# A change to a kernel

A Trainium2 kernel in raw Bass. Each change is traced through the code before it is run; then its result is given, and at the end why.

## The inputs

From the reference program:

~~~python
kernel_name = 'mk_decoder_postln_d2_seqx_r2_1117a1'
~~~

The reference program's inputs, by name, type and shape:

~~~text
x: float32 [8, 100, 512]
ctx_1024: float32 [8, 722, 512]
mask_BxS2_ik0: int32 [8, 722]
L0_attn_lmlg: float32 [512]
L0_attn_theta: float32 [512]
L0_attn_last_conv_init: float32 [512]
L0_xattn_Wq: float32 [512, 512]
L0_xattn_bq: float32 [512]
L0_xattn_Wk: float32 [512, 512]
L0_xattn_bk: float32 [512]
L0_xattn_Wv: float32 [512, 512]
L0_xattn_bv: float32 [512]
L0_xattn_Wo: float32 [512, 512]
L0_xattn_bo: float32 [512]
L0_ffn_U1: float32 [512, 128]
L0_ffn_V1: float32 [128, 2048]
L0_ffn_b1: float32 [2048]
L0_ffn_U2: float32 [2048, 128]
L0_ffn_V2: float32 [128, 512]
L0_ffn_b2: float32 [512]
L1_attn_Wq: float32 [512, 512]
L1_attn_Wk: float32 [512, 512]
L1_attn_Wv: float32 [512, 512]
L1_attn_Wo: float32 [512, 512]
L1_attn_gn_weight: float32 [512]
L1_attn_gn_bias: float32 [512]
L1_xattn_Wq: float32 [512, 512]
L1_xattn_Wkv: float32 [512, 1024]
L1_xattn_Wproj: float32 [512, 512]
L1_xattn_bproj: float32 [512]
L1_ffn_w1_w: float32 [2048, 512]
L1_ffn_w1_s: float32 [2048]
L1_ffn_w2_w: float32 [2048, 512]
L1_ffn_w2_s: float32 [2048]
L1_ffn_h1_w: float32 [2048, 2048]
L1_ffn_h1_s: float32 [2048]
L1_ffn_h2_w: float32 [2048, 2048]
L1_ffn_h2_s: float32 [2048]
L1_ffn_w3_w: float32 [512, 2048]
L1_ffn_w3_s: float32 [512]
~~~

## The kernel

This version passes the check below. Parts that the changes do not touch are left out, as marked.

~~~python
import concourse.bass as bass
from concourse import mybir
from contextlib import ExitStack
from collections import namedtuple
NB, T, D = 8, 100, 512
KEYS = 722
H, HD = 16, 32
P = 128
C = D // P
TOK = NB * T
HALF = TOK // 2
G = H // C
FF = 2048
M = FF // P
EPS = 1e-5
SCALE = HD ** -0.5
BLK = 1024
# ... lines 18 to 21 left out
KC = 128
NKC = -(-KEYS // KC)
PK = NKC * KC
HK = NKC // 2
# ... lines 26 to 29 left out
RANK = 128
TAPS = NB + 1
COLUMNS = [("lmlg", C), ("theta", C), ("init", C), ("bq", C), ("bk", C), ("bv", C), ("gnw", C), ("gnb", C),
# ... lines 33 to 38 left out
BLOCKS = {}
_n = 0
for _name, _k in [("wk0", 2), ("wv0", 2), ("wq0", 2), ("wo0", 2), ("u1", 1), ("v1", 2), ("u2", 2), ("v2", 1),
                  ("rq", 2), ("rk", 2), ("rv", 2), ("ro", 2), ("wk1", 2), ("wv1", 2), ("wq1", 2), ("wo1", 2),
                  ("w12", M), ("h1", 2 * M), ("h2", 2 * M), ("w3", 2 * C)]:
    BLOCKS[_name] = _n
# ... lines 45 to 56 left out
FFN0_BLOCKS = [("u1", 0), ("v1", 0), ("v1", 1), ("u2", 0), ("u2", 1), ("v2", 0)]
# ... lines 58 to 60 left out
def decoder_kernel(nc, d):
    fp32, f32r, i32 = mybir.dt.float32, mybir.dt.float32r, mybir.dt.int32
    ACT, ALU, AX = mybir.ActivationFunctionType, mybir.AluOpType, mybir.AxisListType
    top = [-(-nc.sbuf_base // 64) * 64]
    LIMIT = nc.sbuf_usable_end
    def at(name, shape, dt):
        n = 4
        for x in shape[1:]:
            n *= x
        t = nc.alloc_sbuf_tensor_at(name, shape, dt, offset=top[0])
        top[0] += -(-n // 32) * 32
        assert top[0] <= LIMIT, (name, top[0], LIMIT)
        return t
    def pair(name, shape):
        return Pair(at(name + "_hi", shape, f32r), at(name + "_lo", shape, f32r))
    ctx = ExitStack()
# ... lines 77 to 83 stand in the diff
        cols = at("cols", [P, NCOL], fp32)
        y_at = top[0]
        y = at("y", [T, 2, D], fp32)
        stats = at("stats", [T, 2, 6], fp32)
        mv = at("mv", [T, 2, 2], fp32)
        veps = at("veps", [T, 2, 1], fp32)
        rstd = at("rstd", [T, 2, 1], fp32)
        mhalf = at("mhalf", [P, H], fp32)
        shared_end = top[0]
        xT = pair("xT", [P, C, TOK])
        resid_at = top[0]
        resid = at("resid", [T, 2, D], fp32)
        rows = at("rows", [T, D], fp32)
        phase_at = top[0]
        wkv_at = top[0]
# ... lines 99 to 106 left out
        top[0] = cT_at + 4 * C * KEYS
        ctx_late = at("ctx_late", [P, C, KEYS], fp32)
        top[0] = vv_at
        vv = at("vv", [P, NKC, H // 2, VB], f32r)
        kT_at = top[0]
        kst = at("kst", [P, 2, 2, KH], f32r)
        conv_at = top[0]
        top[0] = kT_at
        ctx_more = at("ctx_more", [P, 2, KEYS], fp32)
        top[0] = conv_at
        kS = at("kS", [P, 2, G, KEYS], f32r)
        qS = at("qS", [P, H, T], f32r)
        u_at = top[0]
        heads_sum = at("heads_sum", [STACK, H, T], fp32)
        nmx = at("nmx", [T, 2, 3], fp32)
        top[0] = u_at
# ... lines 123 to 136 stand in the diff
        top[0] = conv_at
        cin = at("cin", [P, C, TOK], fp32)
        small = lambda n, *s: at(n, [P, *s], fp32)
        e1, th, thn = small("e1", C), small("th", C), small("thn", C)
        kvec, turns, ang, dec, taps = (small(n, C, TAPS) for n in ("kvec", "turns", "ang", "dec", "taps"))
        past = small("past", C, NB)
        top[0] = shared_end
        acc = at("acc", [P, C, TOK], fp32)
        top[0] = wkv_at
        v1, u2 = pair("v1", [P, FF]), pair("u2", [P, M, RANK])
        assert top[0] <= wqo_at
        top[0] = cT_at
        u1, v2 = pair("u1", [P, C, RANK]), pair("v2", [P, D])
        f_p, f_q = pair("f_p", [P, TOK]), pair("f_q", [P, TOK])
        assert top[0] <= vv_at
        top[0] = vv_at
        f_act, f_g = at("f_act", [P, 4, HALF], fp32), pair("f_g", [P, 4, HALF])
        assert top[0] <= kT_at
        top[0] = wkv_at
# ... lines 156 to 158 left out
        top[0] = wqo_at
# ... lines 160 to 164 left out
        top[0] = cT_at
# ... lines 166 to 169 left out
        top[0] = vv_at
# ... lines 171 to 176 left out
        top[0] = kT_at
        rk, rv = pair("rk", [P, C, D]), pair("rv", [P, C, D])
        cosx, sinx = at("cosx", [P, 2, HALF], fp32), at("sinx", [P, 2, HALF], fp32)
        top[0] = shared_end
        h_act = at("h_act", [P, M, TOK], fp32)
        hid = pair("hid", [P, M, TOK])
        fw = pair("fw", [P, 2, BLK])
# ... lines 184 to 204 left out
        w_hi, w_split = sem("w_hi"), sem("w_split")
# ... lines 206 to 214 left out
        A = sems("att_", "ctx_in0 ctx_in1 more_in ctx_hi ctx_even ctx_odd k_mm k_hi k_lo kd_out0 kd_out1 ks_in0 ks_in1 ks_in2 ks_in3 v_mm v_hi v_lo "
                         "q_mm q_hi q_lo q_out0 q_out1 qs_in0 qs_in1 qs_in2 qs_in3 s_mm maxed nm_hi nm t_mm rows_set st_mm exped pt_hi pt_lo pv_mm "
                         "u_done sums r_done z_done x_done o_sum o_scaled o_biased o_hi o_lo resid_done mask_in mask_done "
                         "mask_out pads")
        F = sems("ffn0_", "p_mm p_hi p_lo h_mm h_act h_hi h_lo acc_mm q_hi q_lo")
        R = sems("ret_", "tables_in q_mm q_raw rot_mm cos sin rope zero kb_hi k_ready x_ready q_hi q_ready v_mm v_hi "
# ... lines 221 to 232 left out
        def block_parts(name, i, w):
            n = BLOCKS[name] + i
            tall = w.hi.shape[1] if len(w.hi.shape) == 3 else 1
            wide = min(BLK, w.hi.shape[-1] * tall)
            src = raw[:, n % 2, 0:wide]
            if len(w.hi.shape) == 2:
                sl = slice(wide * i, wide * (i + 1))
                return w.hi[:, sl], w.lo[:, sl], src
            k = wide // w.hi.shape[-1]
            sl = slice(k * i, k * (i + 1))
            return w.hi[:, sl, :], w.lo[:, sl, :], src.rearrange("p (a b) -> p a b", a=k)
# ... lines 244 to 250 left out
        FFN0_W = {"u1": u1, "v1": v1, "u2": u2, "v2": v2}
        def three(out, st, mv_, first, last, n=None):
            nc.tensor.matmul(out, st[0], mv_[0], start=first, stop=False)
            nc.tensor.matmul(out, st[0], mv_[1], start=False, stop=False)
            return nc.tensor.matmul(out, st[1], mv_[0], start=False, stop=last)
        def col(name, c):
            return cols[:, COL_AT[name] + c:COL_AT[name] + c + 1]
# ... lines 258 to 261 left out
        def _(sp):
            def blocks(name, k0, k):
                for i in range(k0, k0 + k):
                    n = BLOCKS[name] + i
                    wait(sp, w_split, n - 1)
# ... lines 267 to 272 left out
            def context_rest(L, b):
                wait_apart(sp, A.k_mm, 2 * C * (NB * L + b))
# ... lines 275 to 281 left out
                k0, kn = HALVES[i]
                wait_apart(sp, A.k_lo, 8 * (NB * L + b) + (2 * g + i + 1))
                sp.dma_start(k_dram[g % 2, :, :, k0:k0 + kn], kst[:, i, :, 0:kn].bitcast(fp32))\
                  .then_inc((A.kd_out0, A.kd_out1)[i], 16)
            def keys_in(L, b, t):
                B, g, j = b + NB * L, t // 2, 2 * (t % 2)
                wait_apart(sp, A.kd_out0, 16 * C * B + 16 * (g + 1))
                wait_apart(sp, A.kd_out1, 16 * C * B + 16 * (g + 1))
                wait_apart(sp, A.st_mm, H * B + 2 * t - 6)
                ks_in = (A.ks_in0, A.ks_in1, A.ks_in2, A.ks_in3)[t % 4]
                for r, x in enumerate((0, 1, 0)):
                    sp.dma_start(kS[HD * r:HD * (r + 1), g % 2, j:j + 2, :].bitcast(fp32),
                                 k_dram[g % 2, HD * j:HD * (j + 2), x, :].rearrange("(j p) n -> p j n", j=2))\
                      .then_inc(ks_in, 16)
                if L == 1:
# ... lines 297 to 308 stand in the diff
                    sp.dma_start(qS[HD * r:HD * (r + 1), G * g:G * (g + 1), :].bitcast(fp32),
                                 q_dram[x, :, g, bass.ds(b * T, T)].rearrange("(j p) t -> p j t", j=G))\
                      .then_inc((A.qs_in0, A.qs_in1, A.qs_in2, A.qs_in3)[g], 16)
            def attention_loads(L):
                def batch(b, last):
                    if not last:
                        context(L, b + 1)
                    keys_out(L, b, 2, 1)
                    keys_in(L, b, 4)
                    keys_out(L, b, 3, 0)
                    keys_in(L, b, 5)
                    if not last:
                        queries_in(L, b + 1, 0)
                    keys_out(L, b, 3, 1)
                    if not last:
                        context_rest(L, b + 1)
                    keys_in(L, b, 6)
                    keys_in(L, b, 7)
                    if not last:
                        queries_in(L, b + 1, 1)
                        queries_in(L, b + 1, 2)
                        keys_out(L, b + 1, 0, 0)
                        keys_out(L, b + 1, 0, 1)
                        keys_in(L, b + 1, 0)
                        keys_in(L, b + 1, 1)
                        keys_out(L, b + 1, 1, 0)
                        queries_in(L, b + 1, 3)
                        keys_out(L, b + 1, 1, 1)
                        keys_in(L, b + 1, 2)
                        keys_in(L, b + 1, 3)
                        keys_out(L, b + 1, 2, 0)
                def first():
                    keys_in(L, 0, 0)
# ... lines 342 to 355 stand in the diff
                    batch(b, False)
                batch(NB - 1, True)
            def row(n, k):
                sp.dma_start(rows[:, :], d[n][:, :].broadcast_to([T, D])).then_inc(rows_in, 16)
            sp.dma_start(cols[:, :], d["cols"]).then_inc(conv_in, 16)
            sp.dma_start(kvec[:, :, :], d["kvec"]).then_inc(conv_in, 16)
            blocks("wk0", 0, 2)
            context(0, 0)
            sp.dma_start(cin[:, :, :], d["xT"]).then_inc(x_in, 16)
            context_more()
            sp.dma_start(ident[:, :], d["ident"]).then_inc(consts_in, 16)
            row("bo", 0)
            sp.dma_start(mask_raw[:, :], d["mask"]).then_inc(A.mask_in, 16)
            blocks("wv0", 0, 2)
            blocks("wq0", 0, 2)
            sp.wait_ge(A.mask_done, 1)
            sp.dma_start(mask_dram[:, :], maskb[:, :]).then_inc(A.mask_out, 16)
            keys_out(0, 0, 0, 0)
            keys_out(0, 0, 0, 1)
# ... lines 375 to 381 stand in the diff
            row("b2", 1)
            for n, k in (("rk", 2), ("rv", 2)):
                blocks(n, 0, k)
            sp.wait_ge(F.h_mm, 2 * M)
            sp.wait_ge(F.acc_mm, 2 * M)
            for t, n in ((ctab, "cos"), (stab, "sin"), (rotm, "rotm"), (decay, "decay")):
                sp.dma_start(t[:], d[n]).then_inc(R.tables_in, 16)
            blocks("ro", 0, 2)
            sp.wait_ge(R.rope, R_UNITS)
            context(1, 0)
            context_more()
            sp.wait_ge(ffn0_resid, NB)
            row("bproj", 2)
            for n in ("wk1", "wv1", "wq1"):
                blocks(n, 0, 2)
# ... lines 397 to 401 left out
            sp.wait_ge(A.o_scaled, 2 * NB)
            with nc.sync.Fori(0, FFN_PAIRS) as i:
                for e in range(2):
                    sp.wait_ge(w_split, 2 * i + (BLOCKS["w12"] + e - 1))
# ... lines 406 to 412 left out
        def _(pool):
            def split_lo(name, i, w):
                n = BLOCKS[name] + i
                hi, lo, src = block_parts(name, i, w)
                pool.wait_ge(w_hi, n + 1)
                nc.gpsimd.tensor_tensor(lo, src, hi, ALU.subtract).then_inc(w_split, 1)
            def context_lo(L, b, c):
                wait_apart(pool, A.ctx_hi, 4 * (b + NB * L) + c + 1)
                nc.gpsimd.tensor_tensor(cT.lo[:, c, :], context_part(b, c), cT.hi[:, c, :], ALU.subtract)\
                  .then_inc((A.ctx_even, A.ctx_odd)[c % 2], 1)
            def probs_lo(L, b, h):
                wait_apart(pool, A.pt_hi, H * (b + NB * L) + h + 1)
                nc.gpsimd.tensor_tensor(pT[:, h % 4, :, T:2 * T], p[:, h % 2, :].rearrange("p (k t) -> p k t", k=NKC),
                                        pT[:, h % 4, :, 0:T], ALU.subtract).then_inc(A.pt_lo, 1)
            def low_values(L, b):
# ... lines 428 to 430 left out
                for j in range(G):
                    r = HD * (1 + j % 2)
                    wait_apart(pool, A.x_done, G * B + j)
                    nc.gpsimd.tensor_copy(lows[HD * j:HD * (j + 1), :, :], heads_sum[r:r + HD, j:H:G, :])                      .then_inc(A.x_done, 1)
                wait_apart(pool, A.x_done, G * B + G)
            def pads(n):
                nc.gpsimd.memset(vv[:, :, :, 2 * HD:3 * HD].bitcast(fp32), 1.0).then_inc(A.pads, 1)
                pool.wait_ge(A.pads, n + 1)
                nc.gpsimd.memset(kS[STACK:TROWS, :, :, :].bitcast(fp32), 1.0).then_inc(A.pads, 1)
                nc.gpsimd.memset(qS[STACK:TROWS, :, :].bitcast(fp32), 1.0).then_inc(A.pads, 1)
                pool.wait_ge(A.pads, n + 3)
            def root(n, s):
                wait_apart(pool, ln_mv, n + 1)
                nc.gpsimd.tensor_scalar(veps[:, s, :], mv[:, s, 1:2], EPS, None, ALU.add).then_inc(ln_eps, 1)
                wait_apart(pool, ln_eps, n + 1)
                nc.gpsimd.tensor_tensor(rstd[:, s, :], veps[:, s, :], mhalf[0:T, 0:1], ALU.pow).then_inc(ln_rstd, 1)
            def add_bias(L, b, s, n, done):
# ... lines 448 to 453 stand in the diff
                        probs_lo(L, b, 2 * t)
                        probs_lo(L, b, 2 * t + 1)
                        if t == 1 and not first:
                            root(base + b - 1, 0)
                        if t == 2:
# ... lines 459 to 464 stand in the diff
                with nc.gpsimd.Fori(1, NB - 1) as b:
                    batch(b, False)
# ... lines 467 to 474 stand in the diff
                split_lo("wk0", i, wk)
            for c in range(C):
                context_lo(0, 0, c)
            pool.wait_ge(A.mask_in, 16)
            nc.gpsimd.tensor_scalar(maskb[:, :], mask_raw[:, :], 0.0, MASKED, ALU.is_equal, ALU.mult)\
              .then_inc(A.mask_done, 1)
            for i in range(2):
                split_lo("wv0", i, wv)
            for i in range(2):
                split_lo("wq0", i, wqo)
            pool.wait_ge(small_ready, 1)
            for b in range(NB):
                root(LN_CONV + b, b % 2)
            pool.wait_ge(conv_done, C * (NB + 1))
# ... lines 489 to 492 left out
            for i in range(2):
                split_lo("wo0", i, wqo)
            attention(0, LN_ATT0)
            for n, w in (("rq", rqo), ("rk", rk), ("rv", rv)):
                for i in range(2):
                    split_lo(n, i, w)
# ... lines 499 to 506 left out
            def rope_sum(u):
# ... lines 508 to 510 left out
                nc.gpsimd.tensor_tensor(qk[u // (2 * C)][:, m, h * HALF:(h + 1) * HALF], cosx[:, u % 2, :],
                                        sinx[:, u % 2, :], ALU.add).then_inc(R.rope, 1)
# ... lines 513 to 524 left out
            for i in range(2):
                split_lo("ro", i, rqo)
            def keys_lo(b):
                wait_apart(pool, R.kb_hi, b + 1)
                nc.gpsimd.tensor_tensor(kb.lo[:, :, :], qk[1][:, :, bass.ds(b * T, T)], kb.hi[:, :, :], ALU.subtract)\
                  .then_inc(R.k_ready, 1)
            def retention_pool(b, prev=True, before=True, after=True):
                if prev:
# ... lines 533 to 535 left out
                    nc.gpsimd.tensor_scalar(geps[:, :], gsum2[:, :], 1.0 / HD, EPS, ALU.mult, ALU.add)\
# ... lines 537 to 550 left out
            for i in range(2):
                split_lo("wk1", i, wk)
            retention_pool(NB + 1, prev=False, after=False)
            for i in range(2):
                split_lo("wv1", i, wv)
            for i in range(2):
                split_lo("wq1", i, wqo)
            pool.wait_ge(ln_in, LN_RET + NB)
            pool.wait_ge(w_split, BLOCKS["wq1"] + 2)
            pads(5)
            for i in range(2):
                split_lo("wo1", i, wqo)
            attention(1, LN_ATT1)
            def ffn_lo(i):
                for e in range(2):
                    wait_apart(pool, w_hi, 2 * i + (BLOCKS["w12"] + e + 1))
                    nc.gpsimd.tensor_tensor(fw.lo[:, e, :], raw[:, e, :], fw.hi[:, e, :], ALU.subtract)\
                      .then_inc(w_split, 1)
# ... lines 569 to 574 left out
        def _(act):
# ... lines 576 to 580 left out
            def weights_hi(name, i, w):
                n = BLOCKS[name] + i
                hi, _, src = block_parts(name, i, w)
                act.wait_ge(raw_in[n % 2], 16 * (n // 2 + 1))
                nc.scalar.activation(hi, src, ACT.Copy).then_inc(w_hi, 1)
            def context_hi(L, b, c):
                B = b + NB * L
                act.wait_ge((A.ctx_in0, A.ctx_in1, A.more_in, A.more_in)[c], (16, 16, 32, 32)[c] * (B + 1))
                if c == 0:
                    wait(act, A.k_mm, 2 * C * B)
                nc.scalar.activation(cT.hi[:, c, :], context_part(b, c), ACT.Copy).then_inc(A.ctx_hi, 1)
            def queries_hi(L):
                for u in range(2 * C):
                    n = 2 * C * L + u
                    act.wait_ge(A.q_mm, n + 1)
                    if u >= 2:
# ... lines 597 to 603 stand in the diff
                n = 8 * (b + NB * L) + 2 * g + i
                k0, kn = HALVES[i]
                act.wait_ge(A.k_mm, n + 1)
                wait(act, (A.kd_out0, A.kd_out1)[i], 16 * (C * (b + NB * L) + g))
                dst = kst[:, i, 0, 0:kn]
                if L == 0:
                    nc.scalar.activation(dst, psJ[:, 0:kn], ACT.Identity, bias=col("bk", g)).then_inc(A.k_hi, 1)
                else:
                    nc.scalar.activation(dst, psJ[:, 0:kn], ACT.Copy).then_inc(A.k_hi, 1)
            def values_hi(L, b, j):
                B = b + NB * L
                act.wait_ge(A.v_mm, NKC * B + j + 1)
                if j == 0:
                    wait(act, A.pv_mm, PAIRS * B)
# ... lines 618 to 621 left out
            def attention(L):
# ... lines 623 to 640 left out
                def sums_and_high_values(b):
# ... lines 642 to 644 left out
                    for j in range(G):
                        r = 2 * HD * (1 - j % 2)
                        cp = nc.scalar.activation(rinv[HD * j:HD * (j + 1), :, :], heads_sum[r:r + HD, j:H:G, :], ACT.Copy)
# ... lines 648 to 652 left out
                def batch(b, last):
                    for t in range(PAIRS):
                        probs(b, 2 * t)
                        probs_hi(b, 2 * t)
                        if t in KEYS_AT:
                            keys_hi(L, b, *KEYS_AT[t])
                        if t in NEXT_KEYS_AT and not last:
                            keys_hi(L, b + 1, *NEXT_KEYS_AT[t])
                        if t in CONTEXT_AT:
                            if not last:
                                context_hi(L, b + 1, CONTEXT_AT[t][0])
                            probs(b, 2 * t + 1)
                            max_rows(b, t + 1)
                            probs_hi(b, 2 * t + 1)
                            if not last:
                                context_hi(L, b + 1, CONTEXT_AT[t][1])
                        else:
                            if t < PAIRS - 1:
# ... lines 671 to 676 stand in the diff
                        keys_hi(L, b + 1, 1, 1)
                    sums_and_high_values(b)
                    if not last:
                        values_hi(L, b + 1, 2)
                        values_hi(L, b + 1, 3)
                        keys_hi(L, b + 1, 2, 0)
                    act.wait_ge(A.o_biased if L == 0 else A.o_scaled, b + 1 + (NB if L else 0))
                    nc.scalar.activation(oT.hi[:, :, :], oraw[:, :, :], ACT.Copy).then_inc(A.o_hi, 1)
                    if not last:
                        values_hi(L, b + 1, 4)
                        max_rows(b + 1, 0)
                        values_hi(L, b + 1, 5)
                max_rows(0, 0)
                batch(0, False)
                with nc.scalar.Fori(1, NB - 1) as b:
# ... lines 692 to 695 left out
            for i in range(2):
                weights_hi("wk0", i, wk)
# ... lines 698 to 704 left out
            for i in range(2):
                weights_hi("wv0", i, wv)
            for i in range(2):
                keys_hi(0, 0, 0, i)
            for i in range(2):
                weights_hi("wq0", i, wqo)
            for j in range(NKC):
                values_hi(0, 0, j)
            for b in range(NB):
                act.wait_ge(ln_in, LN_CONV + b + 1)
                wait(act, ln_x, LN_CONV + b - 1)
                nc.scalar.activation(y[:, b % 2, :], ln_bank[b % 2][0:T, :], ACT.Copy).then_inc(ln_y, 1)
            for b in range(NB):
                transposed_hi(LN_CONV + b, b)
            for i in range(2):
                keys_hi(0, 0, 1, i)
            act.wait_ge(A.mask_out, 16)
            queries_hi(0)
            keys_hi(0, 0, 2, 0)
            act.wait_ge(A.q_mm, 2 * C)
            for i in range(2):
# ... lines 726 to 733 stand in the diff
            for b in range(NB):
                transposed_hi(LN_ATT0 + b, b)
            for i in range(2):
                weights_hi("rk", i, rk)
            for h in range(2):
                act.wait_ge(F.p_mm, h + 1)
                nc.scalar.activation(f_p.hi[:, h * HALF:(h + 1) * HALF], bank4[2 * h][:, 0:HALF], ACT.Copy)\
                  .then_inc(F.p_hi, 1)
            for u in range(2 * M):
                act.wait_ge(F.h_mm, u + 1)
                wait(act, F.h_lo, u - 3)
                nc.scalar.activation(f_act[:, u % 4, :], bank4b[u % 4][:, 0:HALF], ACT.Gelu_apprx_tanh,
                                     bias=col("b1", u // 2)).then_inc(F.h_act, 1)
                if u in (8, 16):
                    weights_hi("rv", u // 8 - 1, rv)
            for h in range(2):
                act.wait_ge(F.acc_mm, 2 * M - 1 + h)
                nc.scalar.activation(f_q.hi[:, h * HALF:(h + 1) * HALF], bank4[2 * h][:, 0:HALF], ACT.Copy)\
                  .then_inc(F.q_hi, 1)
# ... lines 753 to 759 left out
            def operands_hi(b):
                ts = bass.ds(b * T, T)
                wait_apart(act, R.v_mm, b)
# ... lines 763 to 765 left out
                for j in range(G):
                    r = slice(HD * j, HD * (j + 1))
                    last = nc.scalar.activation(qbd.hi[r, :, j, :], qk[0][r, :, ts], ACT.Copy)
                last.then_inc(R.q_hi, 1)
# ... lines 770 to 774 left out
            def ffn_hi(i, e):
                act.wait_ge(raw_in[e], 16 * i + 16 * (BLOCKS["w12"] // 2 + 1))
                nc.scalar.activation(fw.hi[:, e, :], raw[:, e, :], ACT.Copy).then_inc(w_hi, 1)
            def retention_values_hi(b):
                act.wait_ge(R.v_mm, b + 1)
                wait(act, R.pv_mm, C * b)
                nc.scalar.activation(vb.hi[:, :], psT[0:T, 0:D], ACT.Copy).then_inc(R.v_hi, 1)
            def retention_act(b, cur=True, prev=True, after=True):
# ... lines 783 to 790 left out
                if prev:
                    act.wait_ge(R.to_mm, b)
                    wait(act, R.o_lo, b - 1)
                    for c in range(C):
                        last = nc.scalar.activation(r_o[:, c, :], psJ[:, c * T:(c + 1) * T], ACT.Identity,
                                                    bias=col("gnb", c), scale=col("gnw", c))
                    last.then_inc(R.o_affine, 1)
# ... lines 798 to 804 left out
            for i in range(2):
                weights_hi("ro", i, rqo)
# ... lines 807 to 814 left out
            for i in range(2):
                weights_hi("wk1", i, wk)
# ... lines 817 to 819 left out
            for i in range(2):
                weights_hi("wv1", i, wv)
# ... lines 822 to 825 left out
            for i in range(2):
                weights_hi("wq1", i, wqo)
            for j in range(NKC):
# ... lines 829 to 834 left out
            for i in range(2):
                weights_hi("wo1", i, wqo)
# ... lines 837 to 854 left out
            for stage, (name, steps, func) in enumerate((("h1s", M, ACT.Gelu), ("h2s", M, ACT.Gelu),
# ... lines 856 to 861 left out
                def two_chunks(i, last=False, stage=stage, name=name, func=func):
                    for o in range(2):
                        ahead = not (last and o == 1)
# ... lines 865 to 879 left out
                if stage == 2:
                    two_chunks(steps // 2 - 1, last=True)
        @block.vector
        def _(dve):
# ... lines 884 to 888 left out
            def norm_stats(n, s, src):
                nc.vector.bn_stats(stats[:, s, :], src).then_inc(ln_stat, 1)
                wait_apart(dve, ln_stat, n + 1)
                nc.vector.bn_aggr(mv[:, s, :], stats[:, s, :]).then_inc(ln_mv, 1)
            def norm_apply(n, s, src, b):
                dve.wait_ge(ln_rstd, n + 1)
                nc.vector.tensor_scalar(x_res[:, b, :], src,
                                        mv[:, s, 0:1], rstd[:, s, :], ALU.subtract, ALU.mult).then_inc(ln_x, 1)
            def transposed_lo(n, b):
                dve.wait_ge(tx_hi, n + 1)
                sl = slice(b * T, (b + 1) * T)
                nc.vector.tensor_tensor(xT.lo[:, :, sl],
                                        tx_bank[n % 4][:, 0:C * T].rearrange("p (c t) -> p c t", c=C),
                                        xT.hi[:, :, sl], ALU.subtract).then_inc(tx_lo, 1)
            def keys_lo(L, b, g, i):
                kn = HALVES[i][1]
                dve.wait_ge(A.k_hi, 8 * (b + NB * L) + 2 * g + i + 1)
                hi, lo = kst[:, i, 0, 0:kn], kst[:, i, 1, 0:kn]
                if L == 0:
                    nc.vector.scalar_tensor_tensor(lo, psJ[:, 0:kn], col("bk", g), hi, ALU.add, ALU.subtract)\
                      .then_inc(A.k_lo, 1)
                else:
                    nc.vector.tensor_tensor(lo, psJ[:, 0:kn], hi, ALU.subtract).then_inc(A.k_lo, 1)
            def queries_lo(L):
                for u in range(2 * C):
# ... lines 914 to 920 stand in the diff
            def values_lo(L, b, j):
                dve.wait_ge(A.v_hi, NKC * (b + NB * L) + j + 1)
                n = key_rows(j)
                nc.vector.tensor_tensor(values_at(vv, n, j, 1),
                                        v_bank[j][0:n, 0:D].rearrange("p (r e c) -> p r e c", e=2, c=HD),
                                        values_at(vv, n, j, 0), ALU.subtract).then_inc(A.v_lo, 1)
            def context_lo(L, b, c):
                dve.wait_ge(A.ctx_hi, 4 * (b + NB * L) + c + 1)
                nc.vector.tensor_tensor(cT.lo[:, c, :], context_part(b, c), cT.hi[:, c, :], ALU.subtract)\
                  .then_inc((A.ctx_even, A.ctx_odd)[c % 2], 1)
            def attention(L, base):
                def head_max(b, h):
                    wait_apart(dve, A.s_mm, H * (b + NB * L) + h + 1)
                    nc.vector.tensor_reduce(nraw[:, h % 2:h % 2 + 1], psS[0][0:T, 0:KEYS], AX.X, ALU.max, negate=True)\
                      .then_inc(A.maxed, 1)
                def max_parts(b, t):
# ... lines 937 to 940 left out
                    nc.vector.tensor_tensor(nmx[:, :, 2], nraw, nmx[:, :, 1], ALU.subtract).then_inc(A.nm, 1)
                def heads_out(b, t):
                    dve.wait_ge(A.pv_mm, PAIRS * (b + NB * L) + t + 1)
                    nc.vector.tensor_reduce(heads_sum[:, 2 * t:2 * t + 2, :],
                                            psO[0:STACK, 0:4 * T].rearrange("p (e x t) -> p e t x", e=2, x=2), AX.X,
                                            ALU.add).then_inc(A.u_done, 1)
                def inverse_sums(b):
                    dve.wait_ge(A.sums, b + NB * L + 1)
                    nc.vector.reciprocal(rinv[:, :, :], rinv[:, :, :]).then_inc(A.r_done, 1)
                def outputs(b):
# ... lines 951 to 953 left out
                    nc.vector.tensor_tensor(oraw[:, :, :], oraw[:, :, :], lows[:, :, :], ALU.add).then_inc(A.o_sum, 1)
                    dve.wait_ge(A.o_sum, B + 1)
                    dve.wait_ge(A.r_done, B + 1)
                    nc.vector.tensor_tensor(oraw[:, :, :], oraw[:, :, :], rinv[:, :, :], ALU.mult).then_inc(A.o_scaled, 1)
                    if L == 0:
                        dve.wait_ge(A.o_scaled, B + 1)
                        nc.vector.tensor_tensor(oraw[:, :, :], oraw[:, :, :],
                                                cols4("bv", C).unsqueeze(2).to_broadcast([P, C, T]), ALU.add)\
                          .then_inc(A.o_biased, 1)
                def add_residual(b):
# ... lines 964 to 966 left out
                    nc.vector.tensor_tensor(y[:, 0, :], psO[0:T, 0:D], resid[:, 0, :], ALU.add).then_inc(ln_y, 1)
                    dve.wait_ge(ln_y, base + b + 1)
                def batch(b, last, first=False):
                    B = b + NB * L
                    for t in range(PAIRS):
# ... lines 972 to 981 left out
                        if t in NEXT_KEYS_AT and not last:
# ... lines 983 to 987 left out
                        if t in CONTEXT_AT and not last:
# ... lines 989 to 991 left out
                    if not last:
# ... lines 993 to 997 left out
                    if not last:
# ... lines 999 to 1002 left out
                    if not last:
# ... lines 1004 to 1006 left out
                    nc.vector.tensor_tensor(oT.lo[:, :, :], oraw[:, :, :], oT.hi[:, :, :], ALU.subtract)\
                      .then_inc(A.o_lo, 1)
                    if not last:
# ... lines 1010 to 1024 left out
            def reduce_angle(x, n):
                chain(nc.vector.tensor_scalar(n, x, 1.0 / 6.283185307179586, MAGIC, ALU.mult, ALU.add))
                chain(nc.vector.tensor_scalar(n, n, -MAGIC, None, ALU.add))
                for part in TWO_PI:
                    chain(nc.vector.scalar_tensor_tensor(x, n, -part, x, ALU.mult, ALU.add))
# ... lines 1030 to 1041 left out
            chain(nc.vector.tensor_scalar(ang[:, :, :], ang[:, :, :], -1.0, 1.5707963267948966, ALU.mult, ALU.add))
# ... lines 1043 to 1048 left out
            for c in range(C):
                nc.vector.tensor_tensor(acc[:, c, :].rearrange("p (n t) -> p n t", n=NB),
                                        cin[:, c, :].rearrange("p (n t) -> p n t", n=NB),
                                        past[:, c, :].unsqueeze(2).to_broadcast([P, NB, T]), ALU.add)\
                  .then_inc(conv_done, 1)
            for k in range(1, NB):
                for c in range(C):
                    dve.wait_ge(conv_done, C * (k - 1) + c + 1)
                    nc.vector.scalar_tensor_tensor(acc[:, c, k * T:TOK], cin[:, c, 0:TOK - k * T], taps[:, c, k:k + 1],
                                                   acc[:, c, k * T:TOK], ALU.mult, ALU.add).then_inc(conv_done, 1)
# ... lines 1059 to 1062 left out
            for c in range(C):
                dve.wait_ge(conv_done, C * (NB - 1) + c + 1)
                nc.vector.scalar_tensor_tensor(acc[:, c, :], acc[:, c, :], 1.0, cin[:, c, :], ALU.add, ALU.mult)\
                  .then_inc(conv_done, 1)
            for j in range(3, NKC):
# ... lines 1068 to 1082 left out
            def norm(n, b, s, src, other):
# ... lines 1084 to 1086 left out
                nc.vector.tensor_tensor(y[:, s, :], src, other, ALU.add).then_inc(ln_y, 1)
# ... lines 1088 to 1101 left out
            for h in range(2):
                dve.wait_ge(F.p_hi, h + 1)
                sl = slice(h * HALF, (h + 1) * HALF)
                nc.vector.tensor_tensor(f_p.lo[:, sl], bank4[2 * h][:, 0:HALF], f_p.hi[:, sl], ALU.subtract)\
                  .then_inc(F.p_lo, 1)
            for u in range(2 * M):
# ... lines 1108 to 1111 left out
                nc.vector.tensor_tensor(f_g.lo[:, u % 4, :], f_act[:, u % 4, :], f_g.hi[:, u % 4, :], ALU.subtract)\
                  .then_inc(F.h_lo, 1)
            for h in range(2):
                dve.wait_ge(F.q_hi, h + 1)
                sl = slice(h * HALF, (h + 1) * HALF)
                nc.vector.tensor_tensor(f_q.lo[:, sl], bank4[2 * h][:, 0:HALF], f_q.hi[:, sl], ALU.subtract)\
# ... lines 1118 to 1128 left out
            def query_blocks_lo(b):
                ts = bass.ds(b * T, T)
                dve.wait_ge(R.q_hi, b + 1)
                for j in range(G):
                    r = slice(HD * j, HD * (j + 1))
                    last = nc.vector.tensor_tensor(qbd.lo[r, :, j, :], qk[0][r, :, ts], qbd.hi[r, :, j, :],
                                                   ALU.subtract)
                last.then_inc(R.q_ready, 1)
            heads = lambda t: t.rearrange("t (h e) -> t h e", h=H)
            spread = lambda t: t[:, :].unsqueeze(2).to_broadcast([T, H, HD])
            def retention_values_lo(b):
                dve.wait_ge(R.v_hi, b + 1)
                nc.vector.tensor_tensor(vb.lo[:, :], psT[0:T, 0:D], vb.hi[:, :], ALU.subtract).then_inc(R.v_lo, 1)
            def retention_dve(b, cur=True, prev=True, before=True, after=True):
# ... lines 1143 to 1148 left out
                def p_lo(g):
                    dve.wait_ge(R.p_hi, C * b + g + 1)
                    nc.vector.tensor_tensor(pb.lo[:, g % 2, :], p_raw[:, g % 2, :], pb.hi[:, g % 2, :], ALU.subtract)\
# ... lines 1152 to 1157 left out
                if prev:
                    dve.wait_ge(R.g_sq, b)
                    nc.vector.tensor_reduce(gsum2[:, :], heads(gsq[:, :]), AX.X, ALU.add).then_inc(R.g_sum2, 1)
# ... lines 1161 to 1182 left out
                if prev:
                    dve.wait_ge(R.o_hi, b)
                    nc.vector.tensor_tensor(r_oT.lo[:, :, :], r_o[:, :, :], r_oT.hi[:, :, :], ALU.subtract)\
                      .then_inc(R.o_lo, 1)
                if cur:
                    dve.wait_ge(R.pv_mm, C * b + C)
                    nc.vector.tensor_reduce(gsum[:, :], heads(psO[0:T, 0:D]), AX.X, ALU.add).then_inc(R.g_sum, 1)
# ... lines 1190 to 1192 left out
                    nc.vector.tensor_tensor(heads(gd[:, :]), heads(psO[0:T, 0:D]), spread(gneg), ALU.add)\
# ... lines 1194 to 1212 left out
            for j in range(NKC):
# ... lines 1214 to 1227 left out
            def gate_parts(i, q):
# ... lines 1229 to 1232 left out
                nc.vector.tensor_tensor(hid.lo[sl], gated[:, q % 2, :], hid.hi[sl], ALU.subtract).then_inc(E.g_lo, 1)
# ... lines 1234 to 1240 left out
            for k in range(2 * M):
                dve.wait_ge(E.conv_hi, k + 1)
                nc.vector.tensor_tensor(hid.lo[:, k % M, :], h_act[:, k % M, :], hid.hi[:, k % M, :], ALU.subtract)\
# ... lines 1244 to 1246 left out
        def _(pe):
            def keys(L, b, g, i, weights=None):
# ... lines 1249 to 1254 left out
                for c in range(C):
                    if weights:
                        pe.wait_ge(w_split, BLOCKS[weights] + c // 2 + 1)
# ... lines 1258 to 1261 left out
                mm.then_inc(A.k_mm, 1)
            def values(L, b, j):
# ... lines 1264 to 1266 left out
                elif j < 4:
                    wait(pe, A.pt_hi, H * B)
                else:
                    pe.wait_ge(A.v_lo, NKC * B + j - 3)
                n, k0 = key_rows(j), KC * j
                for c in range(C):
                    mm = three(v_bank[j][0:n, 0:D], (cT.hi[:, c, k0:k0 + n], cT.lo[:, c, k0:k0 + n]),
                               (wv.hi[:, c, :], wv.lo[:, c, :]), c == 0, c == C - 1)
                mm.then_inc(A.v_mm, 1)
            def transpose_x(n, b):
                pe.wait_ge(ln_x, n + 1)
                wait(pe, tx_lo, n - 3)
                for c in range(C):
                    mm = nc.tensor.transpose(tx_bank[n % 4][:, c * T:(c + 1) * T], x_res[:, b, c * P:(c + 1) * P],
                                             ident[0:T, 0:T])
# ... lines 1282 to 1288 stand in the diff
                        mm = three(bank4[u % 4][:, 0:HALF], (w.hi[:, c, sl], w.lo[:, c, sl]),
                                   (xT.hi[:, c, tk], xT.lo[:, c, tk]), c == 0, c == C - 1)
                    mm.then_inc(A.q_mm, 1)
            def attention(L, base):
                def scores(b, h):
                    B = b + NB * L
                    g, j = divmod(h, G)
                    if j % 2 == 0:
                        n = 48 * (2 * b + g // 2 + 1) if L == 0 else 64 * (2 * b + g // 2 + 1) + 48 * 2 * NB
                        pe.wait_ge((A.ks_in0, A.ks_in1, A.ks_in2, A.ks_in3)[h // 2 % 4], n)
                    if j == 0:
                        pe.wait_ge((A.qs_in0, A.qs_in1, A.qs_in2, A.qs_in3)[g], 48 * (B + 1))
                    wait(pe, A.maxed, H * B + h)
                    for k0, kn in PIECES:
                        if k0 and h % 2 == 0:
# ... lines 1304 to 1313 left out
                def scores_turned(b, h):
                    B = b + NB * L
                    g, j = divmod(h, G)
                    if h % 2 == 0:
                        pe.wait_ge(A.rows_set, PAIRS * B + h // 2 + 1)
                    if h < 2:
                        pe.wait_ge(A.v_lo, NKC * (B + 1))
                    wait(pe, A.pt_hi, H * B + h - 1)
                    for k in range(NKC):
# ... lines 1323 to 1327 left out
                def weighted(b, h):
# ... lines 1329 to 1334 left out
                    for k in range(NKC):
                        n = key_rows(k)
                        mm = nc.tensor.matmul(psO[0:STACK, 2 * T * e:2 * T * (e + 1)], vv[0:n, k, t, 2 * HD * e:2 * HD * e + STACK],
                                              pT[0:n, h % 4, k, :], start=k == 0, stop=k == NKC - 1)
                    if e == 1:
                        mm.then_inc(A.pv_mm, 1)
                def batch(b, last):
                    for t in range(PAIRS):
# ... lines 1343 to 1351 left out
                        if t in NEXT_KEYS_AT and not last:
# ... lines 1353 to 1360 left out
                    if not last:
                        values(L, b + 1, 0)
                    weighted(b, H - 2)
                    if not last:
                        values(L, b + 1, 1)
                    weighted(b, H - 1)
                    if not last:
# ... lines 1368 to 1376 left out
                    if isinstance(b, int) and b == 0:
                        pe.wait_ge(w_split, BLOCKS[("wo0", "wo1")[L]] + 2)
# ... lines 1379 to 1396 left out
            pe.wait_ge(w_split, 4)
            for j in range(NKC):
# ... lines 1399 to 1410 left out
            for b in range(NB):
                if b == 0:
                    pe.wait_ge(A.v_lo, NKC)
# ... lines 1414 to 1417 left out
            pe.wait_ge(w_split, BLOCKS["wq0"] + 2)
# ... lines 1419 to 1423 left out
            pe.wait_ge(w_split, BLOCKS["v2"] + 1)
# ... lines 1425 to 1431 left out
            for u in range(2 * M + 2):
                if u < 2 * M:
                    m, h = divmod(u, 2)
# ... lines 1435 to 1438 left out
                if u >= 2:
                    m, h = divmod(u - 2, 2)
                    pe.wait_ge(F.h_lo, u - 1)
                    three(bank4[2 * h][:, 0:HALF], (u2.hi[:, m, :], u2.lo[:, m, :]),
# ... lines 1443 to 1454 left out
            pe.wait_ge(w_split, BLOCKS["rk"] + 2)
# ... lines 1456 to 1474 left out
            def retention_values(b):
# ... lines 1476 to 1480 left out
                mm.then_inc(R.v_mm, 1)
# ... lines 1482 to 1522 left out
            pe.wait_ge(w_split, BLOCKS["rv"] + 2)
# ... lines 1524 to 1526 left out
            pe.wait_ge(w_split, BLOCKS["ro"] + 2)
# ... lines 1528 to 1538 left out
            pe.wait_ge(w_split, BLOCKS["wv1"] + 2)
            for j in range(NKC):
# ... lines 1541 to 1543 left out
            pe.wait_ge(A.v_lo, NKC * (NB + 1))
            pe.wait_ge(w_split, BLOCKS["wq1"] + 2)
# ... lines 1546 to 1550 left out
            def gate_units(i):
                for e in range(2):
                    pe.wait_ge(w_split, 2 * i + (BLOCKS["w12"] + e + 1))
# ... lines 1554 to 1568 left out
            for stage, (name, steps) in enumerate((("h1", M // 2), ("h2", M // 2), ("w3", C // 2))):
                def step(i, stage=stage, name=name):
                    for o in range(2):
                        for e in range(2):
                            pe.wait_ge(w_split, 4 * i + (BLOCKS[name] + 2 * o + e + 1))
# ... lines 1574 to 1598 left out
def kernel(**inputs):
# ... lines 1600 to 1604 left out
    def halves(w):
        return np.ascontiguousarray(feats(w, D).reshape(P, 2, BLK).transpose(1, 0, 2))
# ... lines 1607 to 1609 left out
    def padded(w):
        out = np.zeros((1, P, BLK), w.dtype)
# ... lines 1612 to 1618 left out
    names = {"lmlg": "L0_attn_lmlg", "theta": "L0_attn_theta", "init": "L0_attn_last_conv_init", "bq": "L0_xattn_bq",
# ... lines 1620 to 1632 left out
    arrays["v1"] = np.ascontiguousarray(f["L0_ffn_V1"].reshape(P, 2, BLK).transpose(1, 0, 2))
    arrays["u2"] = np.ascontiguousarray(feats(f["L0_ffn_U2"], RANK).reshape(P, 2, BLK).transpose(1, 0, 2))
    arrays["v2"] = padded(f["L0_ffn_V2"])
    w1, w2 = tiles(f["L1_ffn_w1_w"]), tiles(f["L1_ffn_w2_w"])
    blocks = [np.concatenate([w1, w2], axis=2).reshape(M, P, BLK)]
    for m in ("L1_ffn_h1_w", "L1_ffn_h2_w", "L1_ffn_w3_w"):
        w = tiles(f[m])
        blocks.append(w.reshape(w.shape[0], P, 2, BLK).transpose(0, 2, 1, 3).reshape(-1, P, BLK))
# ... lines 1641 to 1665 left out
~~~

## The check

Each version is built for the chip and then run in the instruction-level simulator with its race detector on. The run must end, and the outputs must be finite and agree with the reference within bounds. A version can fail by a data race, a semaphore race, a deadlock, NaN or inf, wrong values, a read of memory that it has not written, or a refusal by the build. The simulator fills memory that was never written with NaN and refuses most reads of bytes that still belong to an earlier tile.

## Change 1, to the kernel above

~~~diff
--- before.py
+++ after.py
@@ -77,7 +77,6 @@
     with ctx:
         def sem(name):
             return ctx.enter_context(nc.semaphore(name))
-        raw_at = top[0]
         raw = at("raw", [P, 2, BLK], fp32)
         x_res = at("x_res", [T, NB, D], fp32)
         ident = at("ident", [P, P], fp32)
@@ -123,14 +122,15 @@
         qst = at("qst", [P, 2, 2, HALF], f32r)
         top[0] = u_at
         mask_raw, maskb = at("mask_raw", [NB, KEYS], i32), at("maskb", [NB, KEYS], fp32)
-        top[0] = raw_at + 4 * BLK
-        rinv, lows = at("rinv", [P, C, T], fp32), at("lows", [P, C, T], fp32)
         top[0] = y_at + 4 * D
         oT_hi = at("oT_hi", [P, C, T], f32r)
         top[0] = resid_at + 4 * D
         oT = Pair(oT_hi, at("oT_lo", [P, C, T], f32r))
         top[0] = shared_end
         pT = at("pT", [P, 4, NKC, 2 * T], f32r)
+        p_at = top[0]
+        rinv, lows = at("rinv", [P, C, T], fp32), at("lows", [P, C, T], fp32)
+        top[0] = p_at
         p = at("p", [P, 2, NKC * T], fp32)
         oraw = at("oraw", [P, C, T], fp32)
         assert top[0] <= shared_end + 2 * 4 * C * TOK
@@ -297,12 +297,12 @@
                     sp.dma_start(kS[STACK:STACK + 1, g % 2, j:j + 2, :].bitcast(fp32),
                                  mask_dram[bass.ds(b, 1), :].unsqueeze(1).to_broadcast([1, 2, KEYS]))\
                       .then_inc(ks_in, 16)
-            def queries_out(L):
-                for u in range(2 * C):
-                    m, h = u // 2, u % 2
+            def queries_out(L, us):
+                for u in us:
+                    h, m = divmod(u, C)
                     sp.wait_ge(A.q_lo, 2 * C * L + u + 1)
                     sp.dma_start(q_dram[:, :, m, h * HALF:(h + 1) * HALF].rearrange("x p t -> p x t"),
-                                 qst[:, u % 2, :, :].bitcast(fp32)).then_inc((A.q_out0, A.q_out1)[h], 16)
+                                 qst[:, u % 2, :, :].bitcast(fp32)).then_inc((A.q_out0, A.q_out1)[u % 2], 16)
             def queries_in(L, b, g):
                 wait_apart(sp, A.st_mm, H * (b + NB * L) + G * (g + 1) - H)
                 for r, x in enumerate((0, 0, 1)):
@@ -342,14 +342,16 @@
                     keys_in(L, 0, 1)
                     keys_out(L, 0, 1, 0)
                     keys_out(L, 0, 1, 1)
-                    queries_out(L)
+                    queries_out(L, range(C))
+                    sp.wait_ge(A.q_out0, 16 * C * L + 32)
+                    sp.wait_ge(A.q_out1, 16 * C * L + 32)
+                    for g in range(C):
+                        queries_in(L, 0, g)
+                    queries_out(L, range(C, 2 * C))
+                    keys_in(L, 0, 2)
+                    keys_in(L, 0, 3)
                     sp.wait_ge(A.q_out0, 16 * C * (L + 1))
                     sp.wait_ge(A.q_out1, 16 * C * (L + 1))
-                    queries_in(L, 0, 0)
-                    keys_in(L, 0, 2)
-                    keys_in(L, 0, 3)
-                    for g in range(1, C):
-                        queries_in(L, 0, g)
                     keys_out(L, 0, 2, 0)
                 first()
                 with nc.sync.Fori(0, NB - 1) as b:
@@ -375,7 +377,6 @@
             blocks("wo0", 0, 2)
             sp.wait_ge(conv_done, C * (NB + 1))
             attention_loads(0)
-            sp.wait_ge(A.o_scaled, NB)
             for n, k in (("u1", 1), ("v1", 2), ("u2", 2), ("v2", 1), ("rq", 2)):
                 blocks(n, 0, k)
             sp.wait_ge(A.resid_done, NB)
@@ -448,6 +449,9 @@
                 wait_apart(pool, ln_y, n - (0 if s is None else 1))
                 s = s or 0
                 nc.gpsimd.tensor_tensor(resid[:, s, :], x_res[:, b, :], rows[:, :], ALU.add).then_inc(done, 1)
+            def split_ffn0(n):
+                name, i = FFN0_BLOCKS[n]
+                split_lo(name, i, FFN0_W[name])
             def attention(L, base):
                 def batch(b, last, first=False):
                     for t in range(PAIRS):
@@ -459,6 +463,10 @@
                             add_bias(L, b, None, base + b, A.resid_done)
                         if t in CONTEXT_AT and not last:
                             context_lo(L, b + 1, CONTEXT_AT[t][0])
+                        if L == 0 and last and t >= 3:
+                            split_ffn0(t - 3)
+                    if L == 0 and last:
+                        pool.wait_ge(w_split, BLOCKS["u2"] + 2)
                     low_values(L, b)
                 pool.wait_ge(rows_in, 16 + 32 * L)
                 batch(0, False, first=True)
@@ -467,8 +475,7 @@
                 batch(NB - 1, True)
                 root(base + NB - 1, 0)
                 if L == 0:
-                    for n, i in FFN0_BLOCKS:
-                        split_lo(n, i, FFN0_W[n])
+                    split_ffn0(5)
             nc.gpsimd.memset(mhalf[:, :], -0.5).then_inc(small_ready, 1)
             nc.gpsimd.memset(nmx[:, :, :], 1.0).then_inc(A.pads, 1)
             for i in range(2):
@@ -597,7 +604,7 @@
                         act.wait_ge((A.q_out0, A.q_out1)[u % 2], 16 * (n // 2))
                     dst, src = qst[:, u % 2, 0, :], bank4[u % 4][:, 0:HALF]
                     if L == 0:
-                        nc.scalar.activation(dst, src, ACT.Identity, bias=col("bq", u // 2)).then_inc(A.q_hi, 1)
+                        nc.scalar.activation(dst, src, ACT.Identity, bias=col("bq", u % C)).then_inc(A.q_hi, 1)
                     else:
                         nc.scalar.activation(dst, src, ACT.Copy).then_inc(A.q_hi, 1)
             def keys_hi(L, b, g, i):
@@ -671,6 +678,12 @@
                                 max_rows(b, t + 1)
                             probs(b, 2 * t + 1)
                             probs_hi(b, 2 * t + 1)
+                        if L == 0 and last and t >= 2:
+                            if t == 2:
+                                act.wait_ge(A.v_mm, NKC * NB)
+                                act.wait_ge(A.k_mm, 2 * C * NB)
+                            n, i = FFN0_BLOCKS[t - 2]
+                            weights_hi(n, i, FFN0_W[n])
                     if not last:
                         values_hi(L, b + 1, 0)
                         values_hi(L, b + 1, 1)
@@ -726,8 +739,6 @@
                 weights_hi("wo0", i, wqo)
             act.wait_ge(A.pads, 5)
             attention(0)
-            for n, i in FFN0_BLOCKS:
-                weights_hi(n, i, FFN0_W[n])
             act.wait_ge(ln_in, LN_ATT0 + NB)
             for i in range(2):
                 weights_hi("rq", i, rqo)
@@ -914,7 +925,7 @@
                     dve.wait_ge(A.q_hi, 2 * C * L + u + 1)
                     hi, lo, src = qst[:, u % 2, 0, :], qst[:, u % 2, 1, :], bank4[u % 4][:, 0:HALF]
                     if L == 0:
-                        nc.vector.scalar_tensor_tensor(lo, src, col("bq", u // 2), hi, ALU.add, ALU.subtract)\
+                        nc.vector.scalar_tensor_tensor(lo, src, col("bq", u % C), hi, ALU.add, ALU.subtract)\
                           .then_inc(A.q_lo, 1)
                     else:
                         nc.vector.tensor_tensor(lo, src, hi, ALU.subtract).then_inc(A.q_lo, 1)
@@ -1282,7 +1293,7 @@
                 mm.then_inc(tx_mm, 1)
             def queries(L, w):
                 for u in range(2 * C):
-                    m, h = u // 2, u % 2
+                    h, m = divmod(u, C)
                     wait(pe, A.q_lo, 2 * C * L + u - 3)
                     for c in range(C):
                         sl, tk = slice(P * m, P * (m + 1)), slice(h * HALF, (h + 1) * HALF)
~~~

### Trace

1. Diff in order.
 - `raw_at` goes. `rinv` and `lows` move from the second half of `raw` onto `p_at`, under `p`.
 - `queries_out(L, us)` takes a range, uses `h, m = divmod(u, C)` and picks q_out by `u % 2`.
 - `first()` stores u = 0..3, waits 32 on each q_out, issues `queries_in` for all g, stores u = 4..7, issues keys_in 2 and 3, and then waits for the full q_out.
 - SP drops `sp.wait_ge(A.o_scaled, NB)` before the FFN0 blocks.
 - Pool and ACT move FFN0 splits into the last batch of layer 0: ACT at t = 2..7, Pool at t = 3..7, one split after it.
 - The `bq` column becomes `u % C` on ACT and DVE; PE `queries` uses the same divmod.

2. `rinv`/`lows`: each is 4·100·4 = 1600 bytes. With NKC = 6, `p` has two slots of 2400 bytes. So `rinv` is slot 0 bytes 0..1600, and `lows` is bytes 1600..3200, across both slots. `oraw` starts at 4800, so it is clear. Can `rinv` be written while Pool still reads `p` for head 14? Both new writers read the complete `heads_sum`. `heads_out` waits `pv_mm` and the PV matmuls consume Pool's `pT` lows; the writers' own leading waits are left out, but their operand already needed that ordering.

3. The other direction: can `probs(b+1, 0)` overwrite `rinv` or `lows` before DVE reads them? ACT ends each batch with `act.wait_ge(A.o_biased if L == 0 else A.o_scaled, ...)`. Both follow the multiply by `rinv`, which follows the add of `lows` through `o_sum`. No overwrite is possible.

4. FFN0 destinations: `v1` lies over wk, `u2` over wv (16384 bytes each), `u1` and `v2` over cT. ACT at t = 2 waits `v_mm` 48 and `k_mm` 64, the full totals for eight batches, so PE has finished reading all three. Pool's lows follow `w_hi`. These overlays are ordered.

5. FFN0 liveness: u1 is block 8. SP issues it only after `keys_in(7)` of the last batch, which waits `st_mm` at H·B + 8, heads 6 and 7 turned. ACT stopped at t = 2 has done `probs_hi` for heads 0..5 and `max_rows(b, 3)`. `scores_turned(7)` needs `pt_hi` H·B + 6 and `rows_set` PAIRS·B + 4; both are available. `keys_out(3, 1)` must also have had its `keys_hi` by t = 2; KEYS_AT is left out, though keys_in 6 with its bound H·B + 6 fits that placement. Later, block 10 needs `w_split` 9 from Pool's t = 3, which needs only ACT's t = 3. Block 13 needs 12 from Pool's t = 6. Pool's drain wait is 11 + 2 = 13, exactly after u2's second split. No cycle shows. Raw slot 1 no longer holds `rinv`, so the dropped wait protects nothing there.

6. Query indices: u = 0..3 is half 0 with m = 0..3, and `bq` column `u % C` = m agrees with PE's weight slice. Slot `u % 2` and q_out `u % 2` agree with ACT's wait 16·(n//2): u = 6 waits 48 for u = 0, 2, 4. The partial wait of 32 covers u = 0, 2 and 1, 3. Batch 0 reads columns 0..100, all in half 0, so the data in `q_dram` is right.

7. What did the old placement of `queries_in` also guarantee? In the old code qs_in followed all of q_out, hence all eight `q_lo`, hence all reads of `qst` and of the query PSUM banks. Now `qs_in` for batch 0 depends only on u = 0..3. PE's first `scores(0, 0)` waits `ks_in0`, `qs_in0` and a `maxed` of 0; for layer 0 its keys were also loaded earlier. PE's own last query waits only `q_lo` at u - 3 = 4. ACT and DVE then still have to read `bank4[u % 4]` for u = 4..7.

8. Timing for that: ACT's u = 6 waits q_out0 at 48, the DMA of u = 4. SP issues that DMA after the four `queries_in`. So qS can arrive while ACT and DVE have yet to read `bank4[2]` and `bank4[3]`. Whether psS shares a bank with bank4 is in left-out lines. If it does, and no left-out wait holds PE back, PE writes a bank that others still read. The Trainium skill's PSUM page says an engine pair on one bank and quadrant must be separated by semaphores, and colliding reads return wrong data.

9. The `qst` bytes, whose addresses are printed: `heads_sum` is placed at `u_at`; then `top[0] = u_at` and `qst` is placed there too. `qst` is 2·2·400·4 = 6400 bytes; `heads_sum` is 16·100·4 = 6400 bytes. DVE's first `heads_out(0, 0)` writes bytes 0..800, inside qst slot 0, which the DMA of u = 6 reads. That DMA's completion is q_out0 = 64. Its only printed waiter is SP, after keys_in 2 and 3. ACT's last wait was 48.

10. Could another edge order it? SP's `keys_out(0, 2, 0)` follows the full wait, and ACT's `keys_hi` of (3, 0) waits kd_out0 at 48, thus that DMA. DVE's `keys_lo` of (3, 0) would inherit the order, but its place relative to `heads_out(0, 0)` is in left-out lines. `pv_mm` 1 itself needs heads 0 and 1, with keys 0 and 1 available. keys_in 2 and 3 are merely issued after the query DMAs, and the Trainium skill's DMA page says completion is not FIFO per issuing engine. No printed wait orders the write after the read.

11. Layer 1 repeats the shape with thresholds 16·C + 32 and the same reuse of `qst`, so the question returns there.

12. Weighing: the `p` overlay and FFN0 prefetch look ordered. The early `queries_in` removes the chain that protected both `qst` under `heads_sum` and the banks still being drained for u = 4..7. The expected first failure is an unordered access at the start of attention batch 0. The remaining doubt lies in the unprinted bank map and DVE batch order.

Verdict before the run: it fails with a data race (chance of passing: 30 in 100).

### Result

The version passed the check. It also gave the right result on a Trainium2 chip.

## Why change 1 passed

A near version failed with a data race:

~~~text
RaceCondition: Serialization hazard (Pool instruction with Q7 core 2 reading SBUF partitions 32-47 then Pool instruction with Q7 core 0 reading SBUF partitions 32-47): the earlier instruction is Pool instruction #237 and engine Pool is only synchronized with Pool instructions through #236 when the current instruction issues; two Q7 cores both reading, or both writing, the same 16 SBUF partitions at the same time can corrupt data and hang the Pool engine (seen on trn2 hardware). Make the Pool engine wait for the earlier instruction's completion before it issues the current one.
Earlier instruction:
[cut]
~~~

From that version to this one:

~~~diff
--- before.py
+++ after.py
@@ -466,4 +466,6 @@
                         if L == 0 and last and t >= 3:
                             split_ffn0(t - 3)
+                    if L == 0 and last:
+                        pool.wait_ge(w_split, BLOCKS["u2"] + 2)
                     low_values(L, b)
                 pool.wait_ge(rows_in, 16 + 32 * L)
~~~

The riskiest place is on Pool in the last batch of layer 0. `split_ffn0(t - 3)` for t = 3..7 issues five subtracts, blocks 8 to 12, the last of them immediately ahead of `low_values`. A split spans partitions 0-127, so Q7 core 2 reads 32-47. In `low_values`, j = 0 gives `r = HD * (1 + j % 2)` = 32, and `heads_sum[r:r + HD, ...]` starts there, so core 0 reads 32-47.

The message states the deciding rule: two Q7 cores may not read, or write, the same 16 partitions at once, and Pool must wait for the earlier instruction's completion. The skill's GPSIMD page adds that consecutive Pool instructions are no barrier.

The near version lacked `pool.wait_ge(w_split, BLOCKS["u2"] + 2)`. Its message names core 2 and then core 0, both reading 32-47, with Pool synchronized only through the instruction before the earlier one; the only line that differs waits on `w_split`, which the splits raise, so the pair fits the last split and the j = 0 copy. Here the threshold is 11 + 2 = 13, and block 12's split makes the count 13. The copy therefore cannot issue before that split completes.

Before the change, no split stood at this point. The FFN0 splits came after `root(base + NB - 1, 0)`.

The next batch's overwrite of `rinv` and `lows` by `p` is ordered through `o_biased`/`o_scaled`, as step 3 says.

The trace in hindsight. Step 5 met the deciding line and did not ask what hazard it guards: "Pool's drain wait is 11 + 2 = 13, exactly after u2's second split". The count is right, but the wait was tested only for deadlock. Nobody asked which Q7 cores read which partitions in the split and in the copy that starts at 32; `r = HD * (1 + j % 2)` showed it.

Steps 7 to 10 did not find an ordering in partly printed code, and step 12 wrongly made that the expected failure. For `qst`, step 10 said completion is not FIFO, but the DMA page also says that a later descriptor's completion on one engine queue guarantees that an earlier one finished reading. The query stores and `keys_in` 2 and 3 share the SP queue, so full `ks_in` counts are evidence about the `qst` reads that the step never weighed. Whether that edge precedes `heads_out(0, 0)` is not settled by the printed lines.

Step 8's bank clash was conditional on a bank map and on PE waits that are not printed. The passing version showed neither race in the checker.

To carry over. When Pool work over all partitions is moved directly ahead of a Pool instruction whose operand starts at another partition, map each Q7 core from the operand's start. Then check that a completion wait separates the two.
